# A change to a kernel

A Trainium2 kernel in raw Bass. Each change is traced through the code before it is run; then its result is given, and at the end why.

## The inputs

From the reference program:

~~~python
kernel_name = 'mk_macaron_d1_jaxref_r4_378d84'
~~~

The reference program's inputs, by name, type and shape:

~~~text
L0_attn_x: float32 [4, 1024, 256]
L0_attn_log_dt: float32 [256]
L0_attn_log_A_real: float32 [256, 32]
L0_attn_A_imag: float32 [256, 32]
L0_attn_C_real: float32 [256, 32]
L0_attn_C_imag: float32 [256, 32]
L0_attn_W: float32 [256, 256]
L0_attn_b: float32 [256]
L0_ffn_w1_w: float32 [1024, 256]
L0_ffn_w1_s: float32 [1024]
L0_ffn_w2_w: float32 [1024, 256]
L0_ffn_w2_s: float32 [1024]
L0_ffn_h1_w: float32 [1024, 1024]
L0_ffn_h1_s: float32 [1024]
L0_ffn_h2_w: float32 [1024, 1024]
L0_ffn_h2_s: float32 [1024]
L0_ffn_w3_w: float32 [256, 1024]
L0_ffn_w3_s: float32 [256]
~~~

## The kernel

This version passes the check below. Parts that the changes do not touch are left out, as marked.

~~~python
from contextlib import ExitStack
import concourse.bass as bass
import numpy as np
from concourse import mybir
ALU = mybir.AluOpType
ACT = mybir.ActivationFunctionType
F32 = mybir.dt.float32
F32R = mybir.dt.float32r
I32 = mybir.dt.int32
AX_X = mybir.AxisListType.X
P = 128
B, L, D, N2, HID = 4, 1024, 256, 32, 1024
TOK = L // 2
TILES = 2 * B
ALL = 2 * TILES
J = TOK // P
KD = D // P
KH = HID // P
EPS = 1e-5
MAGIC = 1.5 * 2.0 ** 23
TWO_PI_DOWN = float(np.nextafter(np.float32(2 * np.pi), np.float32(0)))
PI_DOWN = TWO_PI_DOWN / 2
INV_TWO_PI = float(1 / (2 * np.pi))
LOG2E, LN2_HI, LN2_LO = 1.4426950408889634, 0.693359375, -2.12194440e-4
A8 = L // P
SEEDS = 10
EXPS = SEEDS // 2
NV, NU = 8, 4
PIECE = 16
PIECES = P // PIECE
SPAN = NU * NV
CHUNK = 2048
LINE = 512
WEIGHTS = (2 * KD + 2 * KH) * HID + KH * D
N_CHUNKS = WEIGHTS // CHUNK
AHEAD = 4
FIRST = {0: slice(0, 256), 2: slice(256, 512), 4: slice(512, 1024)}
WARM_UP = 4
PER_U = 3 * KH
ACT_SLOTS = 3
FREQ = (0, 4, 2, 6, 1, 5, 3, 7)
NEG = (3, 6, 7)
C_C, C_S, C_NCI, C_CD, C_SD = 0, 8, 16, 24, 25
C_M, C_N, C_H, C_RE, C_IM, C_NRE = 26, 27, 28, 30, 31, 32
C_C4, C_S4, C_CA, C_SA = 33, 34, 35, 37
N_SMALL = 39
def groups():
    i = np.arange(P)
    return [i, 255 - i, 511 - i, 256 + i, 1023 - i, 768 + i, 512 + i, 767 - i]
def shape_constants():
    i = np.arange(P)
    two = np.pi * np.outer(2 * i + 1, i) / 256
    four = np.pi * np.outer(2 * i + 1, 2 * i + 1) / 512
    c2, s2 = np.cos(two), np.sin(two)
    s2[:, 0] = (-1.0) ** i
    tables = np.stack([c2, s2, c2.T, s2.T, np.cos(four), np.sin(four)], 1)
    f = 8 * i[:, None] + np.array(FREQ)[None, :]
    c, s = np.cos(np.pi * f / (2 * L)) / L, np.sin(np.pi * f / (2 * L)) / L
# ... lines 59 to 67 left out
    eighth = [np.pi * (2 * n + 1) / 2048 for n in (i, 255 - i)]
    cols = [c, s, -ci, cd[:, None], sd[:, None],
            np.stack([2.0 * is_re, -2.0 * (1 - is_re), half == 0, half == 1, is_re, 1 - is_re, -is_re], 1),
            np.cos(quarter)[:, None], np.sin(quarter)[:, None],
            np.stack([np.cos(e) for e in eighth], 1), np.stack([np.sin(e) for e in eighth], 1)]
    return {"tables": tables, "small": np.concatenate(cols, 1), "ident": np.eye(P), "flip": np.eye(P)[::-1]}
def at_u(T, k):
    return T * PER_U + k + 1
def at_gate(T, m):
    return T * KH + m + 1
def at_split(T, k):
    return T * 2 * KH + (k - KH) + 1
def first_of(T):
    return (T - 3) // 2 if T in (5, 7, 9, 11) else None
def second_of(T):
    return (T - 4) // 2 if T in (6, 8, 10, 12) else None
# ... lines 84 to 105 left out
TABLES = {(2, 17): 0, (2, 19): 1, (2, 21): 2, (2, 23): 3, (3, 9): 4, (3, 11): 5, (3, 15): 6, (3, 17): 7}
FACTORS = {(2, 18): 0, (2, 20): 1, (2, 22): 2, (3, 8): 3, (3, 10): 4, (3, 14): 5, (3, 16): 6, (3, 18): 7}
MASKED = {(2, 19): 0, (2, 21): 1, (2, 23): 2, (3, 9): 3, (3, 11): 4, (3, 15): 5, (3, 17): 6, (3, 19): 7}
MULTIPLIED = {(2, 21): 0, (2, 23): 1, (3, 8): 2, (3, 11): 3, (3, 13): 4, (3, 17): 5, (3, 19): 6, (3, 21): 7}
# ... lines 110 to 118 left out
NORMS = norm_calls()
def build(nc, a, out):
    ctx = ExitStack()
    with ctx:
        def sem(name):
            return ctx.enter_context(nc.semaphore(name))
        def scratch(name, shape):
            return nc.dram_tensor(name, shape, F32, kind="Internal").ap()
        x1_d, x2_d = scratch("x1_d", (TILES * TOK, D)), scratch("x2_d", (TILES * TOK, D))
        z2_d = scratch("z2_d", (TILES * TOK, D))
        w_d = scratch("w_d", (P, WEIGHTS))
        k_d = scratch("k_d", (P, 8, 4, D))
        t_d = scratch("t_d", (P, 8 * D))
        arena_bytes = (nc.sbuf_usable_end - nc.sbuf_base - 64) // 32 * 32
        arena = ctx.enter_context(nc.sbuf_tensor("arena", [P, arena_bytes // 4], F32))
        base = (nc.sbuf_base - arena_bytes + 31) // 32 * 32
        size = lambda shape: 4 * int(np.prod(shape[1:]))
        def zone(start, *tensors):
            made = []
            for name, shape, *dt in tensors:
                made.append(nc.alloc_sbuf_tensor_at(name, shape, dt[0] if dt else F32, offset=base + start))
                start += (size(shape) + 31) // 32 * 32
            assert start <= arena_bytes - 32, (start, arena_bytes)
            return (*made, start)
        scales, small, single, LAST = zone(0, ("scales", [P, 4, KH]), ("small", [P, N_SMALL]), ("single", [P, 4]))
        LAST += (LINE - 64 - base - LAST) % LINE
        w3, FRONT = zone(LAST, ("w3", [P, KH, D], F32R))
        raw_3, _ = zone(LAST, ("raw_3", [P, KH * D]))
        flag, expo, FRONT = zone(FRONT, ("flag", [P, 1], I32), ("expo", [P, J]))
        assert (base + FRONT) % LINE == 0
        w1, w2, h1, h2, W0 = zone(FRONT, ("w1", [P, KD, HID], F32R), ("w2", [P, KD, HID], F32R),
                                  ("h1", [P, KH, HID], F32R), ("h2", [P, KH, HID], F32R))
        raws, _ = zone(FRONT, ("raws", [P, WEIGHTS - KH * D]))
        assert _ == W0
        s3, ident, flip, X0 = zone(W0, ("s3", [P, D]), ("ident", [P, P]), ("flip", [P, P]))
        assert (base + X0) % LINE == 0
        count, warm, ones = (single[:, i:i + 1] for i in range(3))
        wmax = single[:, 3:4]
        hid_a_hi, hid_a_lo, hid_b_hi, hid_b_lo, xin, act_o, gz, Z0 = zone(
            X0, ("hid_a_hi", [P, KH, TOK], F32R), ("hid_a_lo", [P, KH, TOK], F32R),
            ("hid_b_hi", [P, KH, TOK], F32R), ("hid_b_lo", [P, KH, TOK], F32R),
            ("xin", [P, J, D]), ("act_o", [P, ACT_SLOTS, TOK]), ("gz", [P, J, D]))
        HB = X0 + 2 * 4 * KH * TOK
        zf, low, _ = zone(HB, ("zf", [P, KD, TOK]), ("low", [P, CHUNK], I32))
        assert _ <= HB + 4 * KH * TOK
        gated = gz[:, :, :].rearrange("p j d -> p (j d)").rearrange("p (m n) -> p m n", m=2)
        zhi, zlo = hid_b_hi[:, 0:KD], hid_b_lo[:, 0:KD]
        zb, wb, fb, tt, ks, tables, stats, mv, vare, rstd, _ = zone(
            Z0, ("zb", [P, 8, D]), ("wb", [P, 8, D]), ("fb", [P, 8, D]), ("tt", [P, 4, D]),
            ("ks", [P, 2, 4, D]), ("tables", [P, 6, P]), ("stats", [P, J, 6]), ("mv", [P, J, 2]), ("vare", [P, J]),
            ("rstd", [P, J]))
        TAB0 = Z0 + 4 * D * (8 + 8 + 8 + 4 + 8)
        C2F, S2F, C2T, S2T, C4, S4 = range(6)
        ga = fb[:, :, :].rearrange("p u d -> p (u d)").rearrange("p (k t) -> p k t", k=KD)
        wt, bias = tt[:, 0:KD], tt[:, KD]
        par, _ = zone(TAB0, ("par", [P, 5, P]))
        tmp, ea, ek, er, et, _ = zone(
            Z0, ("tmp", [P, 21, P]), ("ea", [P, SEEDS, P]), ("ek", [P, EXPS, P]), ("er", [P, EXPS, P]),
            ("et", [P, EXPS, P]))
        vre, vim, ure, uim, ZS = zone(
            Z0, ("vre", [P, 2, P, NV]), ("vim", [P, 2, P, NV]), ("ure", [P, 2, P, NU]), ("uim", [P, 2, P, NU]))
        assert _ <= ZS
        sn, cs, x12, _ = zone(ZS, ("sn", [P, SEEDS, P]), ("cs", [P, SEEDS, P]), ("x12", [P, 2, P]))
        assert _ <= TAB0
        xt, et1, et2, _ = zone(ZS, ("xt", [P, 2, P, NU]), ("et1", [P, P, NU]), ("et2", [P, P, NU]))
        gm, tab, gr, pt, _ = zone(ZS, ("gm", [P, PIECE, 2, SPAN]), ("tab", [P, 2, PIECE, SPAN]),
                                  ("gr", [P, PIECE, SPAN]), ("pt", [P, PIECE, SPAN]))
        assert _ <= TAB0
        ct, _ = zone(TAB0, ("ct", [P, 2, P, 3]))
        kt = zb[:, :, :].rearrange("p u d -> p (u d)").rearrange("p (g r j a) -> p g r j a", g=4, j=2, a=A8)
        ps = ctx.enter_context(nc.psum_tensor("ps", [P, 8, 512], F32))
        s_w = {c: sem(f"s_w{c}") for c in range(2, N_CHUNKS)}
        s_first = [sem(f"s_first{n}") for n in range(len(FIRST))]
        s_x0, s_blank, s_zj, s_ztj, s_zfj = (sem(n) for n in ("s_x0", "s_blank", "s_zj", "s_ztj", "s_zfj"))
        s_ident, s_const, s_par, s_taps, s_tab = (sem(n) for n in ("s_ident", "s_const", "s_par", "s_taps", "s_tab"))
        s_placed, s_raw_d, s_raw, s_scales, s_ahead = (sem(n) for n in (
            "s_placed", "s_raw_d", "s_raw", "s_scales", "s_ahead"))
        s_one, s_low, s_wmax, s_wsum, s_flag, s_s3 = (sem(n) for n in (
            "s_one", "s_low", "s_wmax", "s_wsum", "s_flag", "s_s3"))
        s_step, s_arg, s_fun, s_seed, s_copied, s_units, s_tabled, s_turned, s_factor, s_masked = (sem(n) for n in (
            "s_step", "s_arg", "s_fun", "s_seed", "s_copied", "s_units", "s_tabled", "s_turned", "s_factor", "s_masked"))
# ... lines 200 to 208 left out
        s_of, s_cpo, s_ab, s_oi, s_sco, s_inv, s_yt, s_tr, s_g, s_pj, s_x2, s_x2st = (sem(n) for n in (
            "s_of", "s_cpo", "s_ab", "s_oi", "s_sco", "s_inv", "s_yt", "s_tr", "s_g", "s_pj", "s_x2", "s_x2st"))
        s_prod, s_pre, s_preo, s_wt, s_xc, s_bias = (sem(n) for n in (
            "s_prod", "s_pre", "s_preo", "s_wt", "s_xc", "s_bias"))
        s_mir, s_l1k, s_turn, s_kfin = (sem(n) for n in ("s_mir", "s_l1k", "s_turn", "s_kfin"))
        s_ksl = [sem("s_ksl0"), sem("s_ksl1")]
        s_kst = [sem("s_kst0"), sem("s_kst1")]
        block = ctx.enter_context(nc.Block())
        def turned(i):
            return ks[:, i % 2] if i < 6 else tt[:, :, :] if i == 6 else fb[:, 0:4]
        def bank(i, n=1):
            return ps[:, i:i + n, :].rearrange("p a b -> p (a b)")
        def units(i):
            return ps[:, i, :].rearrange("p (u d) -> p u d", u=2)
        def rows(dram, tile):
            return dram[tile * TOK:(tile + 1) * TOK, :].rearrange("(j p) d -> p j d", p=P)
        def chunk(c):
            return slice(c * CHUNK, (c + 1) * CHUNK)
        def raw(c):
            return raws[:, chunk(c)] if c < N_CHUNKS - 1 else raw_3[:, :]
        def place(c):
            at = c * CHUNK
            for t in (w1, w2, h1, h2, w3):
                flat = t[:, :, :].rearrange("p k n -> p (k n)")
                n = flat.shape[1]
                if at < n:
                    return flat[:, at:at + CHUNK]
                at -= n
        @block.sync
        def _(sp):
            def load_weights(first, last):
                for c in range(first, last):
                    sp.dma_start(raw(c), a["weights"][:, chunk(c)]).then_inc(s_w[c], 16)
            by_columns = lambda t: t[:, 0:2 * CHUNK].rearrange("p (k n) -> p k n", n=HID)
            sp.dma_start(gz[:, 0:2], rows(a["x"], 0)[:, 0:2]).then_inc(s_x0, 16)
            sp.dma_start(gz[:, 2:4], rows(a["x"], 0)[:, 2:4]).then_inc(s_xg, 16)
            sp.dma_start(ident[:, :], a["ident"]).then_inc(s_ident, 16)
            for n, cols in enumerate(FIRST.values()):
                if n == 2:
                    sp.dma_start(scales[:, :, :], a["scales"]).then_inc(s_scales, 16)
                sp.dma_start(by_columns(raws)[:, :, cols], by_columns(a["weights"])[:, :, cols]).then_inc(s_first[n], 16)
            sp.dma_start(s3[:, :], a["w3_s"]).then_inc(s_const, 16)
            sp.dma_start(small[:, :], a["small"]).then_inc(s_const, 16)
            load_weights(2, N_CHUNKS)
            sp.dma_start(par[:, :, :], a["s4d"]).then_inc(s_par, 16)
            sp.dma_start(xin[:, :, :], rows(a["x"], 0)).then_inc(s_xr, 16)
            sp.dma_start(flip[:, :], a["flip"]).then_inc(s_taps, 16)
            sp.wait_ge(s_flag, 1)
            with sp.If(sp.value_load(flag[0:1, 0:1], min_val=0, max_val=0xFFF * P) != 0):
                sp.dma_start(w_d, a["weights"]).then_inc(s_raw_d, 16)
                sp.wait_ge(s_raw_d, 16)
                sp.wait_ge(s_placed, N_CHUNKS)
                sp.wait_ge(s_ahead, AHEAD)
                at = 0
                for t in (w1, w2, h1, h2, w3):
                    flat = t[:, :, :].rearrange("p k n -> p (k n)")
                    sp.dma_start(flat.bitcast(F32), w_d[:, at:at + flat.shape[1]]).then_inc(s_raw, 16)
                    at += flat.shape[1]
                sp.wait_ge(s_raw, 16 * 5)
            def store_x(T):
                sp.wait_ge(s_x, T + 1)
                sp.dma_start(rows(x1_d if T < TILES else out, T % TILES), xin[:, :, :]).then_inc(s_xst, 16)
            def source(T):
                return rows(a["x"] if T < TILES else x2_d, T % TILES)
            def load_next(T):
                if T + 1 < ALL:
                    if T + 1 >= TILES and T % 2 == 1:
                        sp.wait_ge(s_x2st, 32 * ((T + 1 - TILES) // 2 + 1))
                    sp.wait_ge(s_glo, at_gate(T, KH - 1))
                    sp.dma_start(gz[:, :, :], source(T + 1)).then_inc(s_xg, 16)
            def load_residual(T):
                if 1 <= T <= TILES:
                    sp.wait_ge(s_z2, T)
                    sp.dma_start(rows(z2_d, T - 1), xin[:, :, :]).then_inc(s_z2st, 16)
                    sp.wait_ge(s_z2st, 16 * T)
                elif T > TILES:
                    sp.wait_ge(s_xst, 16 * T)
                if T:
                    sp.dma_start(xin[:, :, :], source(T)).then_inc(s_xr, 16)
            def store_taps(i):
                sp.wait_ge(s_kfin, i + 1)
                sp.dma_start(k_d[:, i], turned(i)).then_inc(s_kst[i % 2], 16)
            def load_taps(c, i):
                n = (c - 1) * 8 + i
                if n < 2:
                    sp.wait_ge(s_kst[0], 64)
                    sp.wait_ge(s_kst[1], 64)
                else:
                    sp.wait_ge(s_prod, n - 1)
                sp.dma_start(ks[:, i % 2], k_d[:, i]).then_inc(s_ksl[i % 2], 16)
            def load_batch(c):
                if c == 1:
                    sp.wait_ge(s_turn, 8)
                else:
                    sp.wait_ge(s_tr, c - 1)
                sp.wait_ge(s_z2st, 32 * c)
                for g in range(2):
                    sp.dma_start(zb[:, g * J:(g + 1) * J], rows(z2_d, 2 * (c - 1) + g)).then_inc(s_zb, 16)
            def store_batch(c):
                sp.wait_ge(s_x2, c)
                for g in range(2):
                    sp.dma_start(rows(x2_d, 2 * (c - 1) + g), wb[:, g * J:(g + 1) * J]).then_inc(s_x2st, 16)
            def turn_taps():
                sp.wait_ge(s_kev, 1)
                sp.dma_start(t_d, wb[:, :, :].rearrange("p u d -> p (u d)")).then_inc(s_kd, 16)
                sp.wait_ge(s_kd, 16)
                by_block = t_d.rearrange("(g t) (b f) -> b t g f", g=4, b=4)
                for b in range(4):
                    home = zb[32 * b:32 * b + 32].rearrange("t u d -> t (u d)").rearrange("t (g f) -> t g f", g=4)
                    sp.dma_start(home, by_block[b]).then_inc(s_kt, 16)
# ... lines 319 to 358 left out
            for j in range(J):
                sp.wait_ge(s_x, ALL + j)
                sp.dma_start(rows(out, TILES - 1)[:, j], xin[:, j]).then_inc(s_xst, 16)
            sp.wait_ge(s_xst, 16 * (ALL - 1 + J))
        @block.gpsimd
        def _(pool):
            G = nc.gpsimd
            G.memset(ones[:, :], 1.0)
            G.memset(expo[:, :], -0.5).then_inc(s_one, 1)
            pool.wait_ge(s_one, 1)
            def inverse_root(which, tile):
                n = NORMS[which, tile]
                pool.wait_ge(s_stat, n + 1)
                G.tensor_tensor(rstd[:, :], vare[:, :], expo[:, :], ALU.pow).then_inc(s_rstd, 1)
            def norms(T):
                if norm2_at(T)[0] >= 0:
                    inverse_root("second", T - 1)
                if T + 1 < ALL:
                    inverse_root("first", T + 1)
            inverse_root("first", 0)
            norms(0)
            norms(1)
            pool.wait_ge(s_seed, 1)
            for powers, value in ((vre, 1.0), (vim, 0.0), (ure, 1.0), (uim, 0.0)):
                last = G.memset(powers[:, :, :, 0:1], value)
            last.then_inc(s_units, 1)
            for T in (2, 3, 4):
                norms(T)
            for T in range(5, ALL):
                first, second = first_of(T), second_of(T)
                if second:
                    inverse_root("first", T + 1)
                    pool.wait_ge(s_xc, 32 * second)
                    pool.wait_ge(s_wt, 32 * second)
                    for g in range(2):
                        half = wb[:, g * J:(g + 1) * J]
                        last = G.tensor_tensor(half, half, bias.unsqueeze(1).to_broadcast([P, J, D]), ALU.add)
                    last.then_inc(s_bias, 1)
                    if norm2_at(T)[0] >= 0:
                        inverse_root("second", T - 1)
                elif first:
                    inverse_root("first", T + 1)
                    if norm2_at(T)[0] >= 0:
                        inverse_root("second", T - 1)
                else:
                    norms(T)
        @block.scalar
        def _(act):
            A = nc.scalar.activation
            def hidden(T, k, func, scale):
# ... lines 409 to 412 left out
                if k < ACT_SLOTS:
                    if T:
                        act.wait_ge(s_split, at_split(T - 1, k + PER_U - ACT_SLOTS))
                elif k - ACT_SLOTS < KH:
                    act.wait_ge(s_gate, at_gate(T, k - ACT_SLOTS))
                else:
                    act.wait_ge(s_split, at_split(T, k - ACT_SLOTS))
                source = 2 * (k % 2) if k < KH else k % 4
                A(act_o[:, k % ACT_SLOTS], bank(source), func, scale=scale).then_inc(s_act, 1)
            def load_table(func):
                A(warm[:, :], scales[:, 0, 0:1], func)
            def gated_high(T, m):
                act.wait_ge(s_gate, at_gate(T, m))
                A(hid_a_hi[:, m], gated[:, m % 2], ACT.Copy).then_inc(s_ghi, 1)
            def z_high(T):
                act.wait_ge(s_zt, T)
                A(zhi.rearrange("p k n -> p (k n)"), bank(0, 2), ACT.Copy).then_inc(s_zhi, 1)
            def z_first():
                for j in range(J):
                    act.wait_ge(s_ztj, j + 1)
                    A(zf[:, :, j * P:(j + 1) * P], ps[:, j, 0:KD * P].rearrange("p (k t) -> p k t", k=KD),
                      ACT.Copy).then_inc(s_zfj, 1)
            def sines():
                act.wait_ge(s_arg, 3)
                A(sn[:, :], cs[:, :], ACT.Sin, scale=TWO_PI_DOWN).then_inc(s_fun, 1)
                act.wait_ge(s_fun, 4)
                A(cs[:, :], cs[:, :], ACT.Sin, scale=PI_DOWN).then_inc(s_fun, 1)
            def copy_seeds(homes, v, k):
                for home, seeds in zip(homes, (cs, sn)):
                    A(home[:, :, :, v], seeds[:, k:k + EXPS + 1:EXPS], ACT.Copy).then_inc(s_copied, 1)
            def prepare(T, k):
# ... lines 444 to 463 left out
                if T == 2 and k == 10:
# ... lines 465 to 467 left out
                    A(xt[:, 0], uim[:, 0], ACT.Copy, scale=small[:, C_NRE:C_NRE + 1])
                    A(xt[:, 1], ure[:, 0], ACT.Copy, scale=small[:, C_RE:C_RE + 1]).then_inc(s_turned, 1)
                if (T, k) in MASKED:
                    n = MASKED[T, k]
# ... lines 472 to 477 left out
            def copy_even(c):
                act.wait_ge(s_ef, c + 1)
                A(fb[:, 4:6], units(7), ACT.Copy).then_inc(s_cpe, 1)
            def copy_odd(c):
                act.wait_ge(s_of, c + 1)
                A(tt[:, 0:2], units(5), ACT.Copy)
                A(tt[:, 2:4], units(6), ACT.Copy).then_inc(s_cpo, 1)
            def scale_even(c):
                act.wait_ge(s_ei, c)
                act.wait_ge(s_rb, c + 1)
                A(tt[:, 0:2], units(7), ACT.Copy, scale=small[:, C_S4:C_S4 + 1])
                A(tt[:, 2:4], units(6), ACT.Copy, scale=small[:, C_S4:C_S4 + 1])
                A(zb[:, 4:6], units(5), ACT.Copy).then_inc(s_sce, 1)
            def scale_odd(c):
                act.wait_ge(s_oi, c)
                A(tt[:, 0:2], units(5), ACT.Copy, scale=small[:, C_S4:C_S4 + 1])
                A(tt[:, 2:4], units(4), ACT.Copy, scale=small[:, C_S4:C_S4 + 1])
                A(fb[:, 0:2], units(7), ACT.Copy, scale=small[:, C_S4:C_S4 + 1])
                A(fb[:, 2:4], units(6), ACT.Copy, scale=small[:, C_S4:C_S4 + 1]).then_inc(s_sco, 1)
            def gelus(c):
                act.wait_ge(s_tr, c)
                for k in range(KD):
                    for half in range(2):
                        last = A(ga[:, k, half * TOK:(half + 1) * TOK], bank(4 + 2 * k + half), ACT.Gelu)
                last.then_inc(s_g, 1)
            def finish_taps(i):
                act.wait_ge(s_turn, i + 1)
                k_ = turned(i)
                if i:
                    A(k_[:, 0], k_[:, 3], ACT.Copy)
                A(k_[:, 1], k_[:, 2], ACT.Copy, scale=-1.0).then_inc(s_kfin, 1)
# ... lines 509 to 533 left out
            def round_weights(c):
                act.wait_ge(s_low, max(c, 1))
                A(place(c), raw(c), ACT.Copy).then_inc(s_placed, 1)
            act.wait_ge(s_one, 1)
            A(warm[:, :], ones[:, :], ACT.Silu)
# ... lines 539 to 568 left out
        def _(dve):
            V = nc.vector
            steps = [0]
            def step(ins):
                ins.then_inc(s_step, 1)
                steps[0] += 1
                dve.wait_ge(s_step, steps[0])
            dv = [0]
            def mark(ins):
                ins.then_inc(s_dv, 1)
                dv[0] += 1
            def marked():
                dve.wait_ge(s_dv, dv[0])
            def col(i):
                return small[:, i:i + 1]
# ... lines 584 to 595 left out
            def exp_finish(out_, n):
                h, r_ = et[:, 0:n], er[:, 0:n]
                step(V.scalar_tensor_tensor(r_, h, 1.0, r_, ALU.add, ALU.mult))
                return V.tensor_tensor(out_, r_, ek[:, 0:n], ALU.mult)
# ... lines 600 to 604 left out
            def cross(out_, x0, y0, x1, y1, op):
                V.tensor_tensor(q1, x0, y0, ALU.mult)
                step(V.tensor_tensor(q2, x1, y1, ALU.mult))
                step(V.tensor_tensor(out_, q1, q2, op))
            def power(k):
                return cs[:, k:k + EXPS + 1:EXPS], sn[:, k:k + EXPS + 1:EXPS]
            def product(out_, x, y, temp, part):
                (x0, x1), (y0, y1) = x, (y if part == 0 else y[::-1])
                V.tensor_tensor(out_[part], x0, y0, ALU.mult)
                step(V.tensor_tensor(temp, x1, y1, ALU.mult))
                return V.tensor_tensor(out_[part], out_[part], temp, ALU.add if part else ALU.subtract)
            def third_power(re, im):
                return re[:, :, :, 3], im[:, :, :, 3]
# ... lines 618 to 729 left out
            def lift(i):
                return x12[:, i].unsqueeze(2).to_broadcast([P, P, NU])
# ... lines 732 to 740 left out
            def make_table(n):
                if n >= 2:
                    dve.wait_ge(s_tap, n - 1)
                step(powers_product(tab[:, n % 2], n, uim, ure, 0))
            def make_factors(n):
                if n:
                    dve.wait_ge(s_masked, n)
                powers_product(gr[:, :, :], n, ure, uim, 1).then_inc(s_factor, 1)
# ... lines 749 to 762 left out
            def norm_end(x, which, tile, done):
                dve.wait_ge(s_rstd, NORMS[which, tile] + 1)
                for j in range(J):
                    last = V.tensor_scalar(x[:, j], x[:, j], mv[:, j, 0:1], rstd[:, j:j + 1], ALU.subtract, ALU.mult)
                last.then_inc(done, 1)
# ... lines 768 to 793 left out
            def fold_batch(c):
                dve.wait_ge(s_zb, 32 * c)
                if c > 1:
                    dve.wait_ge(s_x2st, 32 * (c - 1))
                V.tensor_tensor(wb[:, 0:4], zb[:, 0:4], zb[:, 4:8], ALU.add)
                mark(V.tensor_tensor(wb[:, 4:8], zb[:, 0:4], zb[:, 4:8], ALU.subtract))
            def fold_again():
                marked()
                pairs = wb[:, :, :].rearrange("p (t h j) d -> p t h (j d)", t=2, h=2)
                half = lambda i: zb[:, 4 * i:4 * i + 4].rearrange("p (t j) d -> p t (j d)", t=2)
                V.tensor_tensor(half(0), pairs[:, :, 0], pairs[:, :, 1], ALU.add)
                mark(V.tensor_tensor(half(1), pairs[:, :, 0], pairs[:, :, 1], ALU.subtract))
            def fold_third(c):
                marked()
                if c == 1:
                    dve.wait_ge(s_kst[1], 64)
                V.tensor_tensor(fb[:, 0:2], zb[:, 0:7:6], zb[:, 1:8:6], ALU.add)
                mark(V.tensor_tensor(fb[:, 2:4], zb[:, 0:7:6], zb[:, 1:8:6], ALU.subtract))
            def rotate(out0, out1, x0, x1, c_, s_):
                V.tensor_scalar(out0, x1, s_, None, ALU.mult)
                mark(V.tensor_scalar(out1, x0, s_, None, ALU.mult))
                marked()
                V.scalar_tensor_tensor(out0, x0, c_, out0, ALU.mult, ALU.subtract)
                return V.scalar_tensor_tensor(out1, x1, c_, out1, ALU.mult, ALU.add)
            def rotate_quarter():
                last = rotate(fb[:, 4:6], fb[:, 6:8], zb[:, 3:5], zb[:, 2:6:3], col(C_C4), col(C_S4))
                last.then_inc(s_r4, 1)
            def rotate_eighth(j, n):
                if j == 0:
                    dve.wait_ge(s_r4, n)
                x0, x1 = wb[:, 2 + j:5 + j:2], wb[:, j:j + 7:6]
                mark(rotate(zb[:, 2 * j:2 * j + 2], zb[:, 4 + 2 * j:6 + 2 * j], x0, x1, col(C_CA + j), col(C_SA + j)))
            def rotate_odd(h):
                x0, x1 = (zb[:, 0:2], zb[:, 2:4]) if h == 0 else (zb[:, 6:8], zb[:, 4:6])
                marked()
                last = rotate(wb[:, 4 * h:4 * h + 2], wb[:, 4 * h + 2:4 * h + 4], x0, x1, col(C_C4), col(C_S4))
                if h:
                    last.then_inc(s_rb, 1)
                else:
                    mark(last)
            def spectrum_even(c):
                dve.wait_ge(s_cpe, c + 1)
                V.tensor_tensor(fb[:, 6:8], units(6), fb[:, 4:6], ALU.subtract)
                V.tensor_tensor(fb[:, 4:6], units(6), fb[:, 4:6], ALU.add).then_inc(s_xe, 1)
                dve.wait_ge(s_xe, c + 1)
            def spectrum_odd(c):
                dve.wait_ge(s_cpo, c + 1)
                V.tensor_tensor(wb[:, 0:2], units(4), tt[:, 0:2], ALU.add)
                V.tensor_tensor(wb[:, 2:4], units(4), tt[:, 0:2], ALU.subtract)
                V.tensor_tensor(wb[:, 4:6], units(7), tt[:, 2:4], ALU.add)
                V.tensor_tensor(wb[:, 6:8], units(7), tt[:, 2:4], ALU.subtract).then_inc(s_ab, 1)
            def spectrum_odd_again(c):
                dve.wait_ge(s_ab, c + 1)
                V.tensor_tensor(fb[:, 0:4], wb[:, 0:4], wb[:, 4:8], ALU.add)
                mark(V.tensor_tensor(fb[:, 4:8], wb[:, 0:4], wb[:, 4:8], ALU.subtract))
            def block_of(i):
                return units(4 + i) if i < 2 else fb[:, spectrum_at(i)]
# ... lines 851 to 882 left out
            def gather_even():
                marked()
                V.tensor_tensor(tt[:, 0:2], fb[:, 4:6], fb[:, 6:8], ALU.add)
                V.tensor_tensor(tt[:, 2:4], fb[:, 4:6], fb[:, 6:8], ALU.subtract).then_inc(s_pre, 1)
            def inverse_even(c):
                dve.wait_ge(s_sce, c)
                c4 = col(C_C4)
                V.scalar_tensor_tensor(fb[:, 2:4], units(6), c4, tt[:, 0:2], ALU.mult, ALU.add)
                V.scalar_tensor_tensor(fb[:, 0:2], units(7), c4, tt[:, 2:4], ALU.mult, ALU.subtract)
                V.tensor_tensor(fb[:, 4:6], units(4), zb[:, 4:6], ALU.add)
                V.tensor_tensor(fb[:, 6:8], units(4), zb[:, 4:6], ALU.subtract).then_inc(s_uvp, 1)
# ... lines 894 to 903 left out
            def gather_odd(c):
                marked()
                V.tensor_tensor(wb[:, 0:4], fb[:, 0:4], fb[:, 4:8], ALU.add)
                mark(V.tensor_tensor(wb[:, 4:8], fb[:, 0:4], fb[:, 4:8], ALU.subtract))
            def gather_odd_again():
                marked()
                both = lambda t: t.rearrange("p (g u) d -> p g (u d)", u=2)
                x = both(wb[:, :, :])
                o = both(fb[:, :, :])
                V.tensor_tensor(o[:, 0:4:3], x[:, 0:3:2], x[:, 1:4:2], ALU.add)
                V.tensor_tensor(o[:, 1:3], x[:, 0:3:2], x[:, 1:4:2], ALU.subtract).then_inc(s_preo, 1)
            def inverse_odd(c):
                dve.wait_ge(s_sco, c)
                c4 = col(C_C4)
                V.scalar_tensor_tensor(wb[:, 0:2], units(4), c4, tt[:, 0:2], ALU.mult, ALU.add)
                V.scalar_tensor_tensor(wb[:, 2:4], units(5), c4, tt[:, 2:4], ALU.mult, ALU.subtract)
                V.scalar_tensor_tensor(wb[:, 6:8], units(6), c4, fb[:, 0:2], ALU.mult, ALU.add)
                mark(V.scalar_tensor_tensor(wb[:, 4:6], units(7), c4, fb[:, 2:4], ALU.mult, ALU.subtract))
            def unrotate(j):
                x, y = wb[:, 2 * j:2 * j + 2], wb[:, 4 + 2 * j:6 + 2 * j]
                marked()
                last = rotate(fb[:, j:j + 7:6], fb[:, 2 + j:5 + j:2], y, x, col(C_CA + j), col(C_SA + j))
                if j:
                    last.then_inc(s_inv, 1)
                else:
                    mark(last)
            def join(c):
                dve.wait_ge(s_inv, c)
                V.tensor_tensor(wb[:, 0:4], zb[:, 0:4], fb[:, 0:4], ALU.add)
                mark(V.tensor_tensor(wb[:, 4:8], zb[:, 4:8], fb[:, 4:8], ALU.add))
            def join_again():
                marked()
                V.tensor_tensor(zb[:, 0:4], wb[:, 0:4], wb[:, 4:8], ALU.add)
                V.tensor_tensor(zb[:, 4:8], wb[:, 0:4], wb[:, 4:8], ALU.subtract).then_inc(s_yt, 1)
            def update(c):
                dve.wait_ge(s_bias, c)
                dve.wait_ge(s_pj, c)
                for g in range(2):
                    half = wb[:, g * J:(g + 1) * J]
                    last = V.tensor_tensor(half, half, bank(4 + 2 * g, 2).rearrange("p (j d) -> p j d", j=J), ALU.add)
                last.then_inc(s_x2, 1)
# ... lines 945 to 1003 left out
                        products(second, k - 3)
                    if k == 11:
                        gather_odd(second)
                    if k == 12:
                        gather_odd_again()
                    if k == 15:
                        inverse_odd(second)
                    if k in (16, 17):
                        unrotate(k - 16)
                    if k == 18:
                        join(second)
                    if k == 19:
                        join_again()
            def check_weights(c):
                if c > 1:
                    dve.wait_ge(s_w[c], 16)
                words = raw(c).bitcast(I32)
                if c == 1:
                    V.tensor_tensor(low[:, :], raw(0).bitcast(I32), words, ALU.bitwise_or).then_inc(s_low, 1)
                else:
                    dve.wait_ge(s_low, c - 1)
                    V.tensor_tensor(low[:, :], low[:, :], words, ALU.bitwise_or).then_inc(s_low, 1)
            def weigh_bits():
                done = N_CHUNKS - 1
                for n in (CHUNK // 2, CHUNK // 4):
                    dve.wait_ge(s_low, done)
                    V.tensor_tensor(low[:, 0:n], low[:, 0:n], low[:, n:2 * n], ALU.bitwise_or).then_inc(s_low, 1)
                    done += 1
                part = low[:, 0:CHUNK // 4]
                dve.wait_ge(s_low, done)
                V.tensor_scalar(part, part, 0xFFF, None, ALU.bitwise_and).then_inc(s_low, 1)
                dve.wait_ge(s_low, done + 1)
                V.tensor_reduce(wmax[:, 0:1], part, AX_X, ALU.max).then_inc(s_wmax, 1)
            def gate(T, m):
                dve.wait_ge(s_act, at_u(T, m))
                dve.wait_ge(s_u, at_u(T, m))
                if m >= 2:
                    dve.wait_ge(s_glo, at_gate(T, m - 2))
                elif T:
                    dve.wait_ge(s_x, T)
                V.scalar_tensor_tensor(gated[:, m % 2], bank(2 * (m % 2) + 1), scales[:, 1, m:m + 1],
                                       act_o[:, m % ACT_SLOTS], ALU.mult, ALU.mult).then_inc(s_gate, 1)
            def gated_low(T, m):
                dve.wait_ge(s_ghi, at_gate(T, m))
                V.tensor_tensor(hid_a_lo[:, m], gated[:, m % 2], hid_a_hi[:, m].bitcast(F32),
                                ALU.subtract).then_inc(s_glo, 1)
            def split(T, k):
                hi, lo = (hid_b_hi, hid_b_lo) if k < 2 * KH else (hid_a_hi, hid_a_lo)
                source = act_o[:, k % ACT_SLOTS]
                dve.wait_ge(s_act, at_u(T, k))
                V.tensor_copy(hi[:, k % KH], source).then_inc(s_hi, 1)
                dve.wait_ge(s_hi, at_split(T, k))
                V.tensor_tensor(lo[:, k % KH], source, hi[:, k % KH].bitcast(F32), ALU.subtract).then_inc(s_split, 1)
            def z_low(T):
                dve.wait_ge(s_zhi, T)
                V.tensor_tensor(zlo.rearrange("p k n -> p (k n)"), bank(0, 2),
                                zhi.rearrange("p k n -> p (k n)").bitcast(F32), ALU.subtract).then_inc(s_zlo, 1)
            def arrived(j):
                if j == 0:
                    dve.wait_ge(s_x0, 16)
                if j == 2:
                    dve.wait_ge(s_xg, 16)
            V.memset(act_o[:, 0], 0.0).then_inc(s_blank, 1)
            norm_begin(gz, "first", 0, arrived)
            dve.wait_ge(s_rstd, 1)
            for j in range(J):
                V.tensor_scalar(gz[:, j], gz[:, j], mv[:, j, 0:1], rstd[:, j:j + 1], ALU.subtract,
                                ALU.mult).then_inc(s_zj, 1)
            for n in range(len(FIRST)):
                dve.wait_ge(s_first[n], 16)
            check_weights(1)
            for T in range(ALL):
# ... lines 1076 to 1111 left out
                if T < ALL - 1:
                    dve.wait_ge(s_o, T + 1)
                    V.tensor_tensor(gz[:, :, :], bank(2, 2).rearrange("p (j d) -> p j d", j=J),
                                    s3[:, :].unsqueeze(1).to_broadcast([P, J, D]), ALU.mult).then_inc(s_upd, 1)
                    dve.wait_ge(s_upd, T + 1)
                    dve.wait_ge(s_xr, 16 * (T + 1))
                    V.tensor_tensor(xin[:, :, :], xin[:, :, :], gz[:, :, :], ALU.add).then_inc(s_x, 1)
            dve.wait_ge(s_xr, 16 * ALL)
            for j in range(J):
                dve.wait_ge(s_o, ALL + j)
                V.tensor_tensor(gz[:, j], ps[:, 4 + j, 0:D], s3[:, :], ALU.mult).then_inc(s_upd, 1)
                dve.wait_ge(s_upd, ALL + j)
                V.tensor_tensor(xin[:, j], xin[:, j], gz[:, j], ALU.add).then_inc(s_x, 1)
        @block.tensor
        def _(pe):
            MM = nc.tensor.matmul
            def transpose_z(T):
                pe.wait_ge(s_z, T)
                for k in range(KD):
                    for j in range(J):
                        last = nc.tensor.transpose(ps[:, k, j * P:(j + 1) * P], gz[:, j, k * P:(k + 1) * P],
                                                   ident[:, :])
                last.then_inc(s_zt, 1)
            def transpose_first():
                for j in range(J):
                    pe.wait_ge(s_zj, j + 1)
                    for k in range(KD):
                        last = nc.tensor.transpose(ps[:, j, k * P:(k + 1) * P], gz[:, j, k * P:(k + 1) * P],
                                                   ident[:, :])
                    last.then_inc(s_ztj, 1)
            def warm_up():
                pe.wait_ge(s_blank, 1)
                for _ in range(WARM_UP):
                    MM(bank(7), act_o[:, 0, 0:P], act_o[:, 0], start=True, stop=True)
            def product(o, weight, cols, act_, n, dt, after=None):
                for k in range(n):
                    if after:
                        after(k)
                    for i, part in enumerate(act_):
                        last = MM(o, weight[:, k, cols].bitcast(dt), part[:, k].bitcast(dt),
                                  start=(k == 0 and i == 0), stop=(k == n - 1 and i == len(act_) - 1))
                return last
            def layer_one(T, m, dt):
                if T == 0 and m in FIRST:
                    pe.wait_ge(s_first[list(FIRST).index(m)], 16)
                if m == 0:
                    if T:
                        pe.wait_ge(s_zhi, T)
                        pe.wait_ge(s_zlo, T)
                    else:
                        pe.wait_ge(s_zfj, J)
                elif m == 1:
                    if T:
                        pe.wait_ge(s_upd, T)
                else:
                    pe.wait_ge(s_act, at_u(T, m - 2))
                cols, o = slice(m * P, (m + 1) * P), 2 * (m % 2)
                z_parts = (zhi, zlo) if T else (zf[:, :, :],)
                first = lambda c: raw(c).rearrange("p (k n) -> p k n", k=KD)
                product(bank(o), w1 if T else first(0), cols, z_parts, KD, dt).then_inc(s_half, 1)
                if m >= 2:
                    pe.wait_ge(s_gate, at_gate(T, m - 2))
                product(bank(o + 1), w2 if T else first(1), cols, z_parts, KD, dt).then_inc(s_u, 1)
            def of_hidden(k):
                weight, source = (h1, (hid_a_hi, hid_a_lo)) if k < 2 * KH else (h2, (hid_b_hi, hid_b_lo))
                return weight, slice(k % KH * P, (k % KH + 1) * P), source
            def hidden(T, k, dt):
                if k < KH + 4:
                    pe.wait_ge(s_gate, at_gate(T, KH - 2 + (k - KH) // 2))
                else:
                    pe.wait_ge(s_act, at_u(T, k - 4))
                ready = None
                if k == KH:
                    ready = lambda kk: pe.wait_ge(s_glo, at_gate(T, kk))
                if k == 2 * KH:
                    ready = lambda kk: pe.wait_ge(s_split, at_split(T, KH + kk))
                weight, cols, source = of_hidden(k)
                product(bank(k % 4), weight, cols, source, KH, dt, ready).then_inc(s_u, 1)
            def sum_bits():
                pe.wait_ge(s_one, 1)
                pe.wait_ge(s_wmax, 1)
                MM(ps[0:1, 4, 0:1], wmax, ones[:, :], start=True, stop=True).then_inc(s_wsum, 1)
            def hidden_ahead(k):
                pe.wait_ge(s_gate, at_gate(0, KH - 2 + (k - KH) // 2))
                weight, cols, (hi, lo) = of_hidden(k)
                for kk in range(KH):
                    if k == KH:
# ... lines 1199 to 1201 left out
                    if k == KH + AHEAD - 1 and kk == KH - 2:
                        sum_bits()
                    MM(bank(k % 4), weight[:, kk, cols], hi[:, kk], start=kk == 0, stop=False)
                    if kk < KH - 1:
                        MM(bank(k % 4), weight[:, kk, cols], lo[:, kk], start=False, stop=False)
            def hidden_end(k, done):
                weight, cols, (hi, lo) = of_hidden(k)
                MM(bank(k % 4), weight[:, KH - 1, cols], lo[:, KH - 1], start=False, stop=True).then_inc(done, 1)
            def layer_three(T, dt):
                pe.wait_ge(s_act, at_u(T, PER_U - 1))
                for j in range(J):
                    o = ps[:, 2 + j // 2, (j % 2) * D:(j % 2 + 1) * D]
                    for k in range(KH):
                        if j == 0:
                            pe.wait_ge(s_split, at_split(T, 2 * KH + k))
                        for i, part in enumerate((hid_a_hi, hid_a_lo)):
                            last = MM(o, part[:, k, j * P:(j + 1) * P].bitcast(dt), w3[:, k].bitcast(dt),
                                      start=(k == 0 and i == 0), stop=(k == KH - 1 and i == 1))
                last.then_inc(s_o, 1)
            def layer_three_last(dt):
                T = ALL - 1
                pe.wait_ge(s_x2, B)
                def steps_of(j, first, last_):
                    for k in range(first, last_):
                        pe.wait_ge(s_split, at_split(T, 2 * KH + k))
                        for i, part in enumerate((hid_a_hi, hid_a_lo)):
                            last = MM(ps[:, 4 + j, 0:D], part[:, k, j * P:(j + 1) * P].bitcast(dt), w3[:, k].bitcast(dt),
                                      start=(k == 0 and i == 0), stop=(k == KH - 1 and i == 1))
                    return last
# ... lines 1231 to 1243 left out
            def mirror_taps():
                pe.wait_ge(s_kt, 16 * 4)
                pe.wait_ge(s_taps, 16)
                for n, i in enumerate((1, 3, 5, 7)):
                    last = MM(ps[:, 4 + n // 2, (n % 2) * D:(n % 2 + 1) * D], flip[:, :],
                              kt[:, :, :, :, i].rearrange("p g r j -> p j r g"), start=True, stop=True)
                last.then_inc(s_mir, 1)
            def flat(x):
                return x.rearrange("p u d -> p (u d)")
            def quarters(o, sine, cosine, x, done):
                MM(ps[:, o, 0:D], tables[:, sine], x[0], start=True, stop=True)
                last = MM(ps[:, o, D:2 * D], tables[:, cosine], x[1], start=True, stop=True)
                if done:
                    last.then_inc(done, 1)
            def whole(o, table_, x, done=None):
                last = MM(bank(o), tables[:, table_], flat(x), start=True, stop=True)
                if done:
                    last.then_inc(done, 1)
# ... lines 1262 to 1274 left out
            def inverse_even(c):
                pe.wait_ge(s_pre, c)
                quarters(4, S2T, C2T, (fb[:, 0], fb[:, 1]), None)
                quarters(5, S4, C4, (fb[:, 2], fb[:, 3]), None)
                whole(6, C4, tt[:, 0:2])
                whole(7, S4, tt[:, 2:4], s_ei)
            def forward_odd(c):
                pe.wait_ge(s_rb, c + 1)
                if c == 0:
                    pe.wait_ge(s_xe, 1)
                else:
                    pe.wait_ge(s_uvp, c)
                for i, t in enumerate((C4, S4, C4, S4)):
                    whole(4 + i, t, wb[:, 2 * i:2 * i + 2], s_of if i == 3 else None)
            def inverse_odd(c):
                pe.wait_ge(s_preo, c)
                for i, t in enumerate((C4, S4, C4, S4)):
                    whole(4 + i, t, fb[:, 2 * i:2 * i + 2], s_oi if i == 3 else None)
            def transpose_y(c):
                pe.wait_ge(s_yt, c)
                for k in range(KD):
                    for u in range(8):
                        last = nc.tensor.transpose(ps[:, 4 + 2 * k + u // 4, (u % 4) * P:(u % 4 + 1) * P],
                                                   zb[:, u, k * P:(k + 1) * P], ident[:, :])
                last.then_inc(s_tr, 1)
            def project(c):
                pe.wait_ge(s_g, c)
                pe.wait_ge(s_wt, 32 * c)
                for u in range(8):
                    o = ps[:, 4 + u // 2, (u % 2) * D:(u % 2 + 1) * D]
                    for k in range(KD):
                        last = MM(o, ga[:, k, u * P:(u + 1) * P], wt[:, k], start=(k == 0), stop=(k == KD - 1))
                last.then_inc(s_pj, 1)
            def spectral(T, k):
# ... lines 1309 to 1321 left out
                if second and k == 22:
                    transpose_y(second)
            def feed_forward(dt, made):
                for T in range(ALL):
                    if T:
# ... lines 1327 to 1329 left out
                    for k in range(KH if T else KH + made, PER_U):
                        if T == 0 and k == 2 * KH:
                            pe.wait_ge(s_placed, N_CHUNKS)
                        if (T, k) in MULTIPLIED:
                            multiply_taps(MULTIPLIED[T, k])
# ... lines 1335 to 1359 left out
            with pe.Else():
                for k in range(KH, KH + AHEAD):
                    hidden_end(k, s_ahead)
                pe.wait_ge(s_raw, 16 * 5)
                feed_forward(F32, 0)
def spectrum_at(i):
    return slice(2 * i, 2 * i + 2) if i < 4 else slice(2 * (i - 4), 2 * (i - 4) + 2)
NAMES = {"x": (TILES * TOK, D), "weights": (P, WEIGHTS), "scales": (P, 4, KH), "w3_s": (P, D),
         "s4d": (P, 5, P), "proj": (P, KD, D), "bias": (P, D), "tables": (P, 6, P),
         "small": (P, N_SMALL), "ident": (P, P), "flip": (P, P)}
def blocks(m):
    return m.reshape(-1, P, m.shape[-1]).transpose(1, 0, 2)
def kernel(**inputs):
# ... lines 1373 to 1391 left out
    for name, shape in NAMES.items():
        arrays[f"in_{name}"] = np.ascontiguousarray(lay[name]).reshape(shape)
        a[name] = nc.dram_tensor(f"in_{name}", shape, F32, kind="ExternalInput").ap()
    out = nc.dram_tensor("out_x", (TILES * TOK, D), F32, kind="ExternalOutput").ap()
# ... lines 1396 to 1402 left out
~~~

## The check

Each version is built for the chip and then run in the instruction-level simulator with its race detector on. The run must end, and the outputs must be finite and agree with the reference within bounds. A version can fail by a data race, a semaphore race, a deadlock, NaN or inf, wrong values, a read of memory that it has not written, or a refusal by the build. The simulator fills memory that was never written with NaN and refuses most reads of bytes that still belong to an earlier tile. The race detector takes semaphore waits and drains, with what follows from them, as order. Queue order serves between TensorE's matmuls and transposes, except in the row-tile case below; on another engine it does not order a compute instruction's write after an earlier compute instruction's read, whatever the distance. It also counts as data races, when nothing orders them, two engines on one PSUM bank and 32-partition quadrant, reads included; two matmuls from different row tiles of one tiling mode into one bank and quadrant; and two Pool instructions in which different Q7 cores both read or both write the same 16 partitions, the cores being counted from each operand's start partition. A wait on an engine's compute instruction covers its earlier compute instructions. Most reads of SBUF or PSUM bytes last written under another tensor's name are refused, padding included.

## Change 1, to the kernel above

~~~diff
--- before.py
+++ after.py
@@ -37,7 +37,8 @@
 FIRST = {0: slice(0, 256), 2: slice(256, 512), 4: slice(512, 1024)}
 WARM_UP = 4
 PER_U = 3 * KH
-ACT_SLOTS = 3
+ACT_SLOTS = 2
+SKEW = 16
 FREQ = (0, 4, 2, 6, 1, 5, 3, 7)
 NEG = (3, 6, 7)
 C_C, C_S, C_NCI, C_CD, C_SD = 0, 8, 16, 24, 25
@@ -140,25 +141,24 @@
                 start += (size(shape) + 31) // 32 * 32
             assert start <= arena_bytes - 32, (start, arena_bytes)
             return (*made, start)
-        scales, small, single, LAST = zone(0, ("scales", [P, 4, KH]), ("small", [P, N_SMALL]), ("single", [P, 4]))
-        LAST += (LINE - 64 - base - LAST) % LINE
-        w3, FRONT = zone(LAST, ("w3", [P, KH, D], F32R))
-        raw_3, _ = zone(LAST, ("raw_3", [P, KH * D]))
+        shapes = {"w1": (KD, HID, 0), "w2": (KD, HID, 0), "h1": (KH, HID, SKEW), "h2": (KH, HID, SKEW), "w3": (KH, D, SKEW)}
+        scales, small, single, FRONT = zone(0, ("scales", [P, 4, KH]), ("small", [P, N_SMALL]), ("single", [P, 4]))
         flag, expo, FRONT = zone(FRONT, ("flag", [P, 1], I32), ("expo", [P, J]))
-        assert (base + FRONT) % LINE == 0
-        w1, w2, h1, h2, W0 = zone(FRONT, ("w1", [P, KD, HID], F32R), ("w2", [P, KD, HID], F32R),
-                                  ("h1", [P, KH, HID], F32R), ("h2", [P, KH, HID], F32R))
-        raws, _ = zone(FRONT, ("raws", [P, WEIGHTS - KH * D]))
+        FRONT += (-base - FRONT) % LINE
+        *padded, W0 = zone(FRONT, *((n, [P, k, w + skew], F32R) for n, (k, w, skew) in shapes.items()))
+        r12, rh1, rh2, r3, _ = zone(
+            FRONT, ("raw_12", [P, 2 * KD, HID]), ("raw_h1", [P, KH, HID + SKEW]), ("raw_h2", [P, KH, HID + SKEW]),
+            ("raw_w3", [P, KH, D + SKEW]))
+        w1, w2, h1, h2, w3 = (t[:, :, 0:w] for t, (k, w, skew) in zip(padded, shapes.values()))
         assert _ == W0
         s3, ident, flip, X0 = zone(W0, ("s3", [P, D]), ("ident", [P, P]), ("flip", [P, P]))
         assert (base + X0) % LINE == 0
         count, warm, ones = (single[:, i:i + 1] for i in range(3))
         wmax = single[:, 3:4]
-        hid_a_hi, hid_a_lo, hid_b_hi, hid_b_lo, xin, act_o, gz, Z0 = zone(
-            X0, ("hid_a_hi", [P, KH, TOK], F32R), ("hid_a_lo", [P, KH, TOK], F32R),
-            ("hid_b_hi", [P, KH, TOK], F32R), ("hid_b_lo", [P, KH, TOK], F32R),
-            ("xin", [P, J, D]), ("act_o", [P, ACT_SLOTS, TOK]), ("gz", [P, J, D]))
-        HB = X0 + 2 * 4 * KH * TOK
+        hid_a_hi, hid_a_lo, HB = zone(X0, ("hid_a_hi", [P, KH, TOK], F32R), ("hid_a_lo", [P, KH, TOK], F32R))
+        HB += 4 * SKEW
+        hid_b_hi, hid_b_lo, xin, act_o, gz, Z0 = zone(
+            HB, ("hid_b_hi", [P, KH, TOK], F32R), ("hid_b_lo", [P, KH, TOK], F32R), ("xin", [P, J, D]), ("act_o", [P, ACT_SLOTS, TOK]), ("gz", [P, J, D]))
         zf, low, _ = zone(HB, ("zf", [P, KD, TOK]), ("low", [P, CHUNK], I32))
         assert _ <= HB + 4 * KH * TOK
         gated = gz[:, :, :].rearrange("p j d -> p (j d)").rearrange("p (m n) -> p m n", m=2)
@@ -224,21 +224,24 @@
             return dram[tile * TOK:(tile + 1) * TOK, :].rearrange("(j p) d -> p j d", p=P)
         def chunk(c):
             return slice(c * CHUNK, (c + 1) * CHUNK)
+        def of_chunk(c, matrices):
+            for t in matrices:
+                n = t.shape[1] * t.shape[2] // CHUNK
+                if c < n:
+                    at = t.shape[1] // n
+                    return t[:, at * c:at * (c + 1)]
+                c -= n
         def raw(c):
-            return raws[:, chunk(c)] if c < N_CHUNKS - 1 else raw_3[:, :]
+            return of_chunk(c, (r12[:, :, :], rh1[:, :, 0:HID], rh2[:, :, 0:HID], r3[:, :, 0:D]))
+        def by_rows(flat, c):
+            return flat.rearrange("p (k n) -> p k n", k=raw(c).shape[1])
         def place(c):
-            at = c * CHUNK
-            for t in (w1, w2, h1, h2, w3):
-                flat = t[:, :, :].rearrange("p k n -> p (k n)")
-                n = flat.shape[1]
-                if at < n:
-                    return flat[:, at:at + CHUNK]
-                at -= n
+            return of_chunk(c, (w1, w2, h1, h2, w3))
         @block.sync
         def _(sp):
             def load_weights(first, last):
                 for c in range(first, last):
-                    sp.dma_start(raw(c), a["weights"][:, chunk(c)]).then_inc(s_w[c], 16)
+                    sp.dma_start(raw(c), by_rows(a["weights"][:, chunk(c)], c)).then_inc(s_w[c], 16)
             by_columns = lambda t: t[:, 0:2 * CHUNK].rearrange("p (k n) -> p k n", n=HID)
             sp.dma_start(gz[:, 0:2], rows(a["x"], 0)[:, 0:2]).then_inc(s_x0, 16)
             sp.dma_start(gz[:, 2:4], rows(a["x"], 0)[:, 2:4]).then_inc(s_xg, 16)
@@ -246,7 +249,7 @@
             for n, cols in enumerate(FIRST.values()):
                 if n == 2:
                     sp.dma_start(scales[:, :, :], a["scales"]).then_inc(s_scales, 16)
-                sp.dma_start(by_columns(raws)[:, :, cols], by_columns(a["weights"])[:, :, cols]).then_inc(s_first[n], 16)
+                sp.dma_start(r12[:, :, cols], by_columns(a["weights"])[:, :, cols]).then_inc(s_first[n], 16)
             sp.dma_start(s3[:, :], a["w3_s"]).then_inc(s_const, 16)
             sp.dma_start(small[:, :], a["small"]).then_inc(s_const, 16)
             load_weights(2, N_CHUNKS)
@@ -261,9 +264,10 @@
                 sp.wait_ge(s_ahead, AHEAD)
                 at = 0
                 for t in (w1, w2, h1, h2, w3):
-                    flat = t[:, :, :].rearrange("p k n -> p (k n)")
-                    sp.dma_start(flat.bitcast(F32), w_d[:, at:at + flat.shape[1]]).then_inc(s_raw, 16)
-                    at += flat.shape[1]
+                    n = t.shape[1] * t.shape[2]
+                    sp.dma_start(t.bitcast(F32), w_d[:, at:at + n].rearrange("p (k n) -> p k n", k=t.shape[1])).then_inc(
+                        s_raw, 16)
+                    at += n
                 sp.wait_ge(s_raw, 16 * 5)
             def store_x(T):
                 sp.wait_ge(s_x, T + 1)
@@ -1019,10 +1023,10 @@
                     dve.wait_ge(s_w[c], 16)
                 words = raw(c).bitcast(I32)
                 if c == 1:
-                    V.tensor_tensor(low[:, :], raw(0).bitcast(I32), words, ALU.bitwise_or).then_inc(s_low, 1)
+                    V.tensor_tensor(by_rows(low[:, :], 0), raw(0).bitcast(I32), words, ALU.bitwise_or).then_inc(s_low, 1)
                 else:
                     dve.wait_ge(s_low, c - 1)
-                    V.tensor_tensor(low[:, :], low[:, :], words, ALU.bitwise_or).then_inc(s_low, 1)
+                    V.tensor_tensor(by_rows(low[:, :], c), by_rows(low[:, :], c), words, ALU.bitwise_or).then_inc(s_low, 1)
             def weigh_bits():
                 done = N_CHUNKS - 1
                 for n in (CHUNK // 2, CHUNK // 4):
@@ -1167,7 +1171,7 @@
                     pe.wait_ge(s_act, at_u(T, m - 2))
                 cols, o = slice(m * P, (m + 1) * P), 2 * (m % 2)
                 z_parts = (zhi, zlo) if T else (zf[:, :, :],)
-                first = lambda c: raw(c).rearrange("p (k n) -> p k n", k=KD)
+                first = lambda c: raw(c)
                 product(bank(o), w1 if T else first(0), cols, z_parts, KD, dt).then_inc(s_half, 1)
                 if m >= 2:
                     pe.wait_ge(s_gate, at_gate(T, m - 2))
~~~

### Trace

1. The hunks in order.
 - `ACT_SLOTS` goes from 3 to 2, and `SKEW = 16` is new.
 - Layout: w3 moves behind h2, and rows of h1, h2 and w3 are padded by 16 floats. `raws`/`raw_3` become `r12, rh1, rh2, r3`. `w1..w3` become sliced views. hid_b starts 64 bytes later, and act_o has two slots.
 - `raw` and `place` go through `of_chunk`; `by_rows` reshapes flat ranges.
 - The weight loads, the first column loads and the fallback reloads use 3-D patterns.
 - `check_weights` views `low` by rows.
 - `first` drops its rearrange.

2. Space and alignment. scales 128 + small 160 + single 32 = 320, and flag and expo add 64, so FRONT is 384 rounded up until `base + FRONT` is a multiple of 512. The old LAST rounded 320 up to 448 modulo 512 (less base), so LAST+64 was that same number. From there the old weights, w3 included, took 8192·3 + 32768·2 = 90112. The new ones take 8192·2 + 33280·2 + 8704 = 91648, which is 179·512. Then s3, ident and flip add 2048, so X0 stays on a line and `assert (base + X0) % LINE == 0` holds. The raw zone is 16384 + 33280·2 + 8704 = 91648, so `assert _ == W0` holds; the generator between them does not rebind `_`.

3. Behind X0 the old size was 65536 + 4096 + 6144 + 4096 = 79872. The new one is 65536 + 64 + 4096 + 4096 + 4096 = 77888. The net change of Z0 is +1536 − 1984 = −448 bytes, so every zone that starts at Z0, ZS or TAB0 ends 448 bytes earlier. Their relative asserts do not change, and all sizes remain multiples of 32.

4. Does `zf`/`low` still lie inside hid_b_hi? It starts at HB after the `+= 4 * SKEW`, and hid_b_hi starts at that HB too. 4096 + 8192 = 12288 ≤ 16384. It does not touch hid_a or hid_b_lo. Closed by the assert.

5. Chunk map. N_CHUNKS = 22528/2048 = 11.
 - `raw(0)`: r12 has n = 4·1024/2048 = 2 and at = 2, giving rows 0:2. `raw(1)` gives rows 2:4.
 - `raw(2)`: c becomes 0 in rh1, n = 4, at = 2, rows 0:2. `raw(5)` gives rows 6:8, and `raw(9)` rows 6:8 of rh2.
 - `raw(10)`: r3 has n = 8·256/2048 = 1 and at = 8, all rows.
 - `place(0)` is w1 (n = 1, at = 2), `place(1)` is w2, then 2..5 h1, 6..9 h2, 10 w3.
 The shapes of place and raw agree for each c: [P,2,1024], or [P,8,256] for 10. raw_h1 begins 16384 into the zone, as h1 does after w1 and w2; raw_h2 and h2 are at 49664, raw_w3 and w3 at 82944. The in-place rounding therefore reads and writes the same addresses with the same steps.

6. Does the DRAM side deliver the right elements? `by_rows(a["weights"][:, chunk(c)], c)` splits 2048 into 2×1024, or 8×256 for chunk 10. Chunk 2 starts at float 4096, where h1 begins, so its two runs are h1 rows 0 and 1. `r12[:, :, cols]` is [P,4,cols], and `by_columns` is also [P,4,cols] over the first 4096 floats. Equal. Partitions stay in dim 0, and later steps stay inside the tensor's row, as the Trainium skill's SBUF page demands of operands.

7. Could padding be read unwritten or under a foreign name? Matmuls read `weight[:, k, cols]` with cols below 1024, and `w3[:, k]` is 256 wide after the slice `0:w`. `raw(c)` slices off the skew too. At T = 0, layer one reads r12, written by the loads into r12 and awaited by `s_first`. h1, h2, w3 are written by `A(place(c), raw(c), ACT.Copy)` under their own names. No read covers floats 1024..1039 or 256..271.

8. `check_weights(1)`: low as [P,2,1024], raw(0), raw(1) likewise. At c = 10 low becomes [P,8,256], matching words. All 2048 words of low are written at c = 1, and later passes wait `s_low, c - 1`. `weigh_bits` then halves the flat view as before. Whether the OR into a maximum is zero does not depend on position, so the regrouping is harmless. `round_weights(c)` waits `max(c, 1)`, after the check has read raw(c). Closed.

9. Fallback branch: `n = t.shape[1] * t.shape[2]` gives 2048, 2048, 8192, 8192, 2048, which sums to 22528. Each source reshapes to t's own [k, n]. `s_raw` still receives 5 × 16. Closed.

10. Two activation slots: can ACT overwrite a slot still being read?
 - k = 0, T > 0: waits at_split(T−1, 22). Split 22 reads slot 0. k = 1 waits split 23, slot 1.
 - k = 2: waits gate 0, reader of slot 0. k = 9 waits gate 7, slot 1.
 - k = 10: waits split 8, slot 0. k = 23 waits split 21, slot 1.
 PER_U = 24 is even, so parity carries over tiles. Split's two readers are ordered: the copy raises `s_hi`, which is awaited before the subtract that raises `s_split`. The warm-up matmuls read slot 0 as before; the waits of ACT's `hidden` on the matmul results are left out.

11. Can the tighter wait deadlock? ACT at k now needs DVE past k−2. Gate m needs act m, u m and glo m−2; glo m−2 needs ghi m−2. PE layer one needs act m−2 and gate m−2, so at m = 7 it needs act 5 and gate 5, behind all the others. In hidden, PE k = 8..11 needs gates 6, 6, 7, 7, and k = 12 needs act 8, which needs gate 6. k = 16 needs splits 8..15, each needing only an act of the same k, and act 15 needs split 13. The chain descends every time.

12. Side work: a cycle would need DVE, at a step j before split j+1, to wait for ACT work placed behind hidden j+3. The printed tables run the other way: factor 1 at (2,20) waits masked 0 at (2,19), and factor 4 at (3,10) waits masked 3, table slot (3,9) for n = 4 being later. These need the same or an earlier step. The placement of `gated_high` and parts of `prepare`, `spectral` and the DVE loop is left out. A lag of three or more steps there cannot be excluded, but no printed line shows one.

13. New values and operands: w1..w3 are views, used only by indexing, `.bitcast` and `.shape`, as `zhi` and `raw(c)` are used. Row step 1040 floats is small. Left-out lines might still name `raws`; no such line is printed.

14. Weighing: the address map, shapes, space and slot waits all close. The riskiest access is ACT's write to `act_o[:, k % 2]` one slot sooner, closed by the waits on `at_gate(T, k - ACT_SLOTS)` and `at_split(T, k - ACT_SLOTS)`. The remaining doubt is a cycle through left-out side work. The forecast is that the version passes.

Verdict before the run: it passes the check (chance of passing: 85 in 100).

### Result

The version passed the check. It also gave the right result on a Trainium2 chip.

## Why change 1 passed

A near version read memory that it had not written, or went out of bounds:

~~~text
RuntimeError: Attempt to read data for sbuf tensor w1_raw_59 (id: 17) accessed memory that's potentially conflicting with
  - r12_64 (line 145, 
~~~

From that version to this one:

~~~diff
--- before.py
+++ after.py
@@ -136,9 +136,4 @@
         size = lambda shape: 4 * int(np.prod(shape[1:]))
         def zone(start, *tensors):
-            import builtins
-            _st=start
-            for name, shape, *dt in tensors:
-                builtins.print(name, base+_st, (base+_st)%64,(base+_st)%128,(base+_st)%256, (base+_st)%512,(base+_st)%2048, (base+_st)%16384, file=__import__('sys').stderr)
-                _st += (size(shape) + 31) // 32 * 32
             made = []
             for name, shape, *dt in tensors:
@@ -152,9 +147,9 @@
         FRONT += (-base - FRONT) % LINE
         *padded, W0 = zone(FRONT, *((n, [P, k, w + skew], F32R) for n, (k, w, skew) in shapes.items()))
-        *padded_raw, _ = zone(FRONT, *((n + "_raw", [P, k, w + skew]) for n, (k, w, skew) in shapes.items()))
+        r12, rh1, rh2, r3, _ = zone(
+            FRONT, ("raw_12", [P, 2 * KD, HID]), ("raw_h1", [P, KH, HID + SKEW]), ("raw_h2", [P, KH, HID + SKEW]),
+            ("raw_w3", [P, KH, D + SKEW]))
         w1, w2, h1, h2, w3 = (t[:, :, 0:w] for t, (k, w, skew) in zip(padded, shapes.values()))
-        r1, r2, rh1, rh2, r3 = (t[:, :, 0:w] for t, (k, w, skew) in zip(padded_raw, shapes.values()))
         assert _ == W0
-        r12, _ = zone(FRONT, ("r12", [P, 2 * KD, HID]))
         s3, ident, flip, X0 = zone(W0, ("s3", [P, D]), ("ident", [P, P]), ("flip", [P, P]))
         assert (base + X0) % LINE == 0
@@ -238,5 +233,5 @@
                 c -= n
         def raw(c):
-            return of_chunk(c, (r1, r2, rh1, rh2, r3))
+            return of_chunk(c, (r12[:, :, :], rh1[:, :, 0:HID], rh2[:, :, 0:HID], r3[:, :, 0:D]))
         def by_rows(flat, c):
             return flat.rearrange("p (k n) -> p k n", k=raw(c).shape[1])
~~~

The easiest place to break was the name under which chunks 0 and 1 are read. Their bytes arrive through `sp.dma_start(r12[:, :, cols], ...)`. They are then read by `check_weights(1)`, by rounding through `raw(c)`, and by `layer_one` at `T = 0` through `first(0)` and `first(1)`. The line that keeps this right is `return of_chunk(c, (r12[:, :, :], rh1[:, :, 0:HID], ...))`: chunks 0 and 1 resolve to `r12`, and later chunks are loaded and read through the same `raw(c)`.

The near version took `r1, r2` from a separate `w1_raw`/`w2_raw` zone and declared `r12` over the same bytes. Its `raw(0)` therefore read `w1_raw` after a write under `r12`. That is the pair in the message, "sbuf tensor w1_raw_59 ... r12_64"; the reading instruction is not named. The rule comes from the check: most reads of bytes last written under another tensor's name are refused. By the code the addresses agree (`w2_raw` starts 8192 bytes in, where row 2 of `r12` starts), so this was naming, not misplaced data. The near version on a chip: not run.

The two-slot `act_o` is guarded by the waits on `at_gate(T, k - ACT_SLOTS)` and `at_split(T, k - ACT_SLOTS)`. The shifts in layout cancel only in part: +1536 for weights, +64 and −2048 behind `X0`, so `Z0` drops 448 bytes.

The trace in hindsight. The forecast was right. Step 7 decided it: it matched the loads into `r12` with the reads of `r12` at `T = 0`, and steps 5 and 10 closed addresses and slots.

One aside in step 12 is false: "table slot (3,9) for n = 4 being later". (3,9) comes before (3,10), where factor 4 is made, and is the same step as masked 3. The other recounted figures hold.

Steps 12 and 13 rested on left-out lines. The pass settles that no cycle arises from the side work on the executed path and that no left-out line names `raws`. No step showed how the rounding of chunks 0 and 1 is ordered after the `T = 0` matmuls read `r12`; the lines placing `round_weights` are left out.

To carry over. When overlaid SBUF tensors are split or renamed, check for each chunk that every reader resolves to the same tensor name that the last write used, even where the byte addresses are identical.
